# A change to a kernel

A Trainium2 kernel in raw Bass. Each change is traced through the code before it is run; then its result is given, and at the end why.

## The inputs

From the reference program:

~~~python
kernel_name = 'mk_adaln_d1_jaxref_r8_edb1f9'
~~~

The reference program's inputs, by name, type and shape:

~~~text
L0_attn_x: float32 [1, 2048, 256]
L0_attn_A_log: float32 [256, 16]
L0_attn_D_param: float32 [256]
L0_attn_x_proj_w: float32 [160, 256]
L0_attn_dt_proj_w: float32 [256, 128]
L0_attn_dt_proj_b: float32 [256]
L0_ffn_gate_w: float32 [704, 256]
L0_ffn_up_w: float32 [704, 256]
L0_ffn_down_w: float32 [256, 704]
L0_ffn_gate_s: float32 [704]
L0_ffn_up_s: float32 [704]
L0_ffn_down_s: float32 [256]
L0_c: float32 [1, 256]
L0_wmod: float32 [256, 1536]
~~~

## The kernel

This version passes the check below. Parts that the changes do not touch are left out, as marked.

~~~python
import concourse.bass as bass
import concourse.mybir as mybir
from contextlib import ExitStack
F32 = mybir.dt.float32
F32R = mybir.dt.float32r
I32 = mybir.dt.int32
ALU = mybir.AluOpType
ACT = mybir.ActivationFunctionType
P = 128
T = 2048
D = 256
HALVES = D // P
N = 16
R = 128
INTER = 704
FULL = INTER // P
REST = INTER - FULL * P
EPS = 1e-5
CHUNK = [512, 512, 512, 512]
NCH = len(CHUNK)
TOK0 = [sum(CHUNK[:c]) for c in range(NCH)]
NBLK = [s // P for s in CHUNK]
BLK0 = [t // P for t in TOK0]
NPAIR = [b // 2 for b in NBLK]
PAIR0 = [b // 2 for b in BLK0]
UNITS = NCH * N
COL_ALOG = 0
COL_D = COL_ALOG + HALVES * N
COL_DTB = COL_D + HALVES
COL_GS = COL_DTB + HALVES
COL_US = COL_GS + FULL + 1
COL_C = COL_US + FULL
NPACK = COL_C + HALVES
POOL_C = [[3, 5, 7, 9, 11, 13]] + [[1, 3, 5, 7, 9, 11, 13]] * (NCH - 3) + [[1, 3, 5, 6, 7, 10, 13]] + [[1, 2, 4, 5, 7, 8, 10, 12, 13]]
DVE_C = [[n for n in range(N) if n not in at] for at in POOL_C]
CGROUPS = [[at[i:i + 2] for i in range(0, len(at), 2)] for at in POOL_C]
CORDER = [(c, g) for c in range(NCH) for g in range(len(CGROUPS[c]))]
BC_SLOT = 6
PLAN = {
    "vector": [
        (17.5, "K hdn4"), (1.5, "K x2"), (2, "K st0"), (2.5, "K st1"), (2.5, "K agg"), (19, "K out0"), (21, "K out1"),
        (7.5, "K lo0"), (8, "K lo1"), (8, "F clo"), (9.5, "F delta0"), (10.5, "F delta1"),
        (-3, "F st0"), (-3, "F st1"), (-2.5, "F agg"),
        (14.5, "K hdn5"), (15, "K hdn1"), (15.5, "K hdn0"), (16.5, "K hdn2"), (17, "K hdn3"),
    ],
    "gpsimd": [
        (11, "F u"), (-1, "F nmr"), (4, "K nmr"),
    ],
    "scalar": [
        (-1.5, "F rstd"), (0, "F xn0"), (0.5, "F xn1"), (2.5, "F hmod0"), (3, "F hmod1"), (3.5, "K rstd"),
        (4.5, "F abs0"), (4.5, "F zb0"), (5, "F abs1"), (5, "F zb1"), (5, "K xn0"), (5.5, "K xn1"), (6, "F exp0"),
        (6.5, "F exp1"), (7, "K hi0"), (7.5, "K hi1"), (7.5, "F bc"),
        (7.5, "F chi"), (8.5, "F ln0"), (10, "K gate0"), (10.5, "F ln1"), (10.5, "K gate1"), (11.5, "K gate2"),
        (12, "K gate3"), (12.5, "K mixed"), (13, "K gate4"), (13.5, "K silu"),
    ],
    "tensor": [
# ... lines 57 to 62 left out
        (-7, "B 0"), (-5, "B 1"), (-3, "B 2"), (-1, "B 3"), (1, "B 4"), (3, "B 5"), (5, "B 6"), (7, "B 7"),
        (-4, "C 0"), (0, "C 1"), (4, "C 2"), (8, "C 3"),
    ],
}
SECOND_LATER = {"st0": -7, "st1": -7, "agg": -7}
FIRST = {
    "vector": [
        (0, "F st0"), (0, "F st1"), (0, "F agg"), (1, "S xpT"), (4, "S mod"), (4, "S W"), (5, "S diag"),
        (7, "F clo"), (8, "F delta0"), (8, "F u0"), (8, "F drive0"), (9, "F delta1"), (9, "F u1"), (9, "F drive1"),
        (6, "S equal"), (16.5, "S mod2"), (17.5, "S gb"), (20.5, "S wb"), (31, "S same"),
    ],
    "gpsimd": [
        (0, "F nmr"), (25, "S down"),
    ],
    "scalar": [
        (0, "F rstd"), (0, "F xn0"), (0, "F xn1"), (3, "F hmod0"), (3, "F hmod1"), (3, "S hi0"), (3, "S hi1"),
        (4, "F bc"), (4, "F chi"),
        (5, "F abs0"), (5, "F exp0"), (6, "F zb0"), (6, "F ln0"), (6, "F abs1"), (6, "F exp1"), (7, "F zb1"), (7, "F ln1"),
        (16.5, "S same0"), (17.5, "S same1"), (18, "S same2"), (27, "S down0"), (27.5, "S down1"),
        (28, "S down2"), (29, "S down3"), (30, "S down4"), (31, "S down5"),
    ],
    "tensor": [
        (0, "S warm"), (0, "S warm"), (0, "S xpT"), (0, "S mod"), (1, "S W"), (2, "F xT"),
        (2, "S warm"), (2, "F bc"), (3, "F z"), (5, "F sp"), (5, "S brow"), (16, "S mod2"), (17, "S gb"), (18, "S wb"),
        (30, "S same"),
    ],
    "sync": [
        (1, "S x"), (1, "S ffn"), (1, "S wmod"), (6, "F bc"), (20, "S down"), (26, "S xs"),
    ],
}
CLOSING = {
    "vector": [
        (1.5, "K x2"), (1.5, "K st0"), (2, "K st1"), (2, "K agg"), (6.5, "K lo0"), (7, "K lo1"),
        (13, "K hdn5"), (13.5, "K hdn0"), (14, "K hdn1"), (16.5, "K hdn2"), (16.5, "K hdn3"), (16.5, "K hdn4"),
        (18, "K out0"), (18, "K out1"),
    ],
    "gpsimd": [
        (3, "K nmr"),
    ],
    "scalar": [
        (3, "K rstd"), (4.5, "K xn0"), (5, "K xn1"), (6, "K hi0"), (6.5, "K hi1"), (8.5, "K gate0"), (8.5, "K gate1"),
        (9.5, "K gate2"), (10.5, "K gate3"), (10.5, "K gate4"), (11.5, "K mixed"), (12.5, "K silu"),
    ],
    "tensor": [
        (5, "K h2T"), (7, "K gate0"), (7, "K gate1"), (8, "K gate2"), (9, "K gate3"), (9, "K gate4"), (10, "K mixed"),
        (11, "K up0"), (12, "K up1"), (14, "K up2"), (14, "K up3"), (15, "K up4"),
        (17, "K down0"), (17, "K down1"), (17, "K down2"), (17, "K down3"),
    ],
    "sync": [
        (18, "K out0"), (19, "K out1"),
        (-4, "C 0"), (-1, "C 1"), (2, "C 2"), (5, "C 3"), (8, "C 4"),
    ],
}
SPREAD = {
    "vector": [
        (21.5, "K out0"), (24.5, "K out1"),
# ... lines 119 to 128 left out
FINAL = {
# ... lines 130 to 150 left out
SIDE = 3
RING_DECAY = 2
BANKS = SIDE + 1 + RING_DECAY
PLACE = {
    "F xT": (2, 0), "F z": (2, 0), "F bc": 1, "F sp": (2, 2), "K h2T": (2, 0),
    "K gate0": 0, "K gate1": 1, "K gate2": 0, "K gate3": 1, "K gate4": 0, "K mixed": 2,
    "K up0": 1, "K up1": 0, "K up2": 2, "K up3": 0, "K up4": 1, "K down": (1, 1),
    "S xpT": 2, "S W": 2, "S brow": 2, "S mod2": 0, "S gb": 1, "S wb": 1, "S same": 1,
}
PLACE_CLOSING = {
    "K h2T": (0, 1), "K gate0": 2, "K gate1": 0, "K gate2": 1, "K gate3": 2, "K gate4": 0, "K mixed": 1,
    "K up0": 2, "K up1": 0, "K up2": 1, "K up3": 2, "K up4": 0, "K down": (1, 2),
}
PLACE_FINAL = {
    "K h2T": (0, 1), "K gate0": 3, "K up0": 4, "K mixed": 5, "K gate1": 0, "K up1": 2,
    "K gate2": 3, "K up2": 4, "K gate3": 1, "K up3": 0, "K gate4": 2, "K up4": 3, "K down": (5, 4),
}
PLACE_LAST = {"F bc": 3}
PLACE_FIRST = {"F xT": (0, 1), "S mod": 3, "F z": (4, 5), "F bc": 2, "F sp": (0, 1)}
LEAD = 3
ADD_LAG = 3
KEEP_LAG = 1
WARM_UP = 24
KEEP_WARM = 5
RING_DRV = 12
RING_STATE = 4
EQUAL = [(RING_DRV - 3 + i, slice(first, min(first + HALVES * 512, HALVES * 2 * INTER)))
         for i, first in enumerate(range(0, HALVES * 2 * INTER, HALVES * 512))]
GROUP = 2
RING_B = 3
RING_C = 3
FIRST_F = -1
LAST = NCH + 1
def finish(chunk, name):
    if chunk == 0 and name[:4] in ("down", "out0", "out1"):
        return SPREAD
    return FINAL if chunk == NCH - 1 else CLOSING if chunk == NCH - 2 else PLAN
def side_tasks(engine, step, slot):
    for plan in (PLAN, FIRST, SPREAD, CLOSING, FINAL):
        for start, task in plan[engine]:
            kind, name = task.split(" ")
            for later in (0, SECOND_LATER.get(name, 2)) if kind == "F" and plan is PLAN else (0,):
                at = start + later
                if at % N != slot:
                    continue
                if plan is FIRST:
                    chunk = step - FIRST_F - at // N
                    if chunk != 0:
                        continue
                else:
                    chunk = int(step - at // N + {"F": 1, "K": -1, "B": 0, "C": 0}[kind])
                    if not 0 <= chunk < NCH or (kind, chunk) == ("F", 0) or \
                            kind == "F" and (chunk == 1) != (later != 0) or \
                            kind == "K" and plan is not finish(chunk, name):
                        continue
                if kind == "C" and ((plan is CLOSING) != (chunk == NCH - 1) or int(name) >= len(CGROUPS[chunk])):
                    continue
                if name in ("down2", "down3", "out1", "xn1", "st1") and NBLK[chunk] < 4:
                    continue
                yield kind, name, int(chunk)
def add_slot(c, n):
    return min(n + (ADD_LAG if c < NCH - 1 or n < N - 3 else 2), N)
def adds_at(step, slot):
    for c in (step - 1, step):
        for n in range(N):
            if 0 <= c < NCH and c * N + add_slot(c, n) == step * N + slot:
                yield c, n
def lagged(step, slot, lag):
    j = step * N + slot - lag
    return [divmod(j, N)] if 0 <= j < UNITS else []
def bank_uses():
    order, count = {}, [0] * BANKS
    for step in range(FIRST_F, LAST + 1):
        for slot in range(N):
            for kind, name, c in side_tasks("tensor", step, slot):
                key = f"{kind} {name}"
                place = PLACE_FINAL if kind == "K" and c == NCH - 1 else \
                    PLACE_CLOSING if kind == "K" and c == NCH - 2 else PLACE_LAST if (key, c) == ("F bc", NCH - 1) else \
                    PLACE_FIRST if key in PLACE_FIRST and c == 0 \
                    else PLACE
                if key in ("F xT", "F z", "F sp", "K h2T"):
                    uses = [((key, c, h), place[key][h]) for h in range(HALVES)]
                elif name[:4] == "down":
                    blk = int(name[-1])
                    uses = [(("K down", c, blk // 2), place["K down"][blk // 2])] if blk % 2 == 0 else []
                elif name == "warm":
                    uses = []
                else:
                    uses = [((key, c, 0), place[key])]
                for use, bank in uses:
                    order[use] = bank, count[bank]
                    count[bank] += 1
    return order
def adaln_block(nc, x, wmod, pack, down_s, xprojT, dtprojT, gateT, upT, downT, out):
    USE = bank_uses()
    MAXC = max(CHUNK)
    ctx = ExitStack()
    with ctx:
        def sb(name, shape, dtype=F32):
            return ctx.enter_context(nc.sbuf_tensor(name, shape, dtype))
        def psum(name, words=512):
            return ctx.enter_context(nc.psum_tensor(name, [P, words], F32))
        def sem(name):
            return ctx.enter_context(nc.semaphore(name))
# ... lines 255 to 260 left out
        ffn_sb = sb("ffn_sb", [P, HALVES, 2 * INTER])
        ffn_hi = sb("ffn_hi", [P, HALVES, 2 * INTER], F32R)
        same = sb("same", [P, len(EQUAL)])
# ... lines 264 to 269 left out
        A = sb("A", [P, HALVES * N])
# ... lines 271 to 273 left out
        mod = sb("mod", [P, 12])
# ... lines 275 to 280 left out
        wb = sb("wb", [P, 2 * FULL + 1])
# ... lines 282 to 289 left out
        rstd = {k: sb(f"rstd_{k}", [P, 4]) for k in "FK"}
        nmr = {k: sb(f"nmr_{k}", [P, 4]) for k in "FK"}
# ... lines 292 to 298 left out
        brow = [sb(f"brow{i}", [P, GROUP, MAXC]) for i in range(RING_B)]
        crow = [sb(f"crow{i}", [P, GROUP, MAXC]) for i in range(RING_C)]
        drv = [sb(f"drv{i}", [P, HALVES, MAXC]) for i in range(RING_DRV)]
        state = [sb(f"state{i}", [P, HALVES, MAXC]) for i in range(RING_STATE)]
# ... lines 303 to 306 left out
        bc_dram = nc.dram_tensor("bc_dram", (2 * N, T), F32, kind="Internal").ap()
        sums = psum("sums", MAXC // P * D)
        decay = [psum(f"decay{i}")[:, :] for i in range(RING_DECAY)]
        rows_ps = psum("rows_ps")[:, :]
# ... lines 311 to 316 left out
        ffn_loaded = sem("ffn_loaded")
# ... lines 318 to 332 left out
        side_full = [sem(f"side_full{i}") for i in range(BANKS)]
# ... lines 334 to 336 left out
        scan_done = sem("scan_done")
        last_kept = [sem(f"last_kept{i}") for i in range(RING_STATE)]
        prod_dve = sem("prod_dve")
        prod_pool = sem("prod_pool")
        sel_ready = sem("sel_ready")
        row_ready = sem("row_ready")
# ... lines 343 to 370 left out
        out_stored = sem("out_stored")
        def upto_scan(c, n, h):
            return (c * N + n) * HALVES + h + 1
        def upto_drive(c, n):
            return c * N + n
        def upto_added(c, n):
            return c * N + n + 1
        def upto_kept(c, n):
            j = c * N + n
            return last_kept[j % RING_STATE], 16 * (j // RING_STATE + 1)
        def rows_upto(c):
            return sum(map(len, DVE_C[:c]))
        def upto_prod(c, n, h=HALVES - 1):
            if n in POOL_C[c]:
                return prod_pool, sum(map(len, POOL_C[:c])) + POOL_C[c].index(n) + 1
            return prod_dve, (rows_upto(c) + DVE_C[c].index(n)) * HALVES + h + 1
        def u_made(c):
            return (u_ready, c) if c else (first_u_ready, HALVES)
        def c_group(c, n):
            return next((CORDER.index((c, g)), at.index(n)) for g, at in enumerate(CGROUPS[c]) if n in at)
        def side_bank(use):
            i, k = USE[use]
            return side[i], i, k
        def emptied(use):
            i, k = USE[use]
            return side_free[i], k + 1
        def filled(use):
            i, k = USE[use]
            return side_full[i], k + 1
# ... lines 400 to 405 left out
        def flat(tile):
            return tile[:, :, :].rearrange("p k i -> p (k i)")
        def equal_to(to, part):
            return flat(drv[to])[:, 0:part.stop - part.start]
        @block.sync
        def _(sp):
            def load_x(c):
                b0, b1 = BLK0[c], BLK0[c] + NBLK[c]
                sp.dma_start(resid[:, b0:b1, :], x_dram[:, b0:b1, :]).then_inc(x_loaded[c], 16)
            def load_brow(c, g):
                group = (c * N) // GROUP + g
                sp.wait_ge(bc_stored, 16 * (c + 1))
                if group >= RING_B:
                    sp.wait_ge(drive_ready, GROUP * (group - RING_B + 1) - 1)
                skip = 1 if group == 0 else 0
                rows = bc_dram[g * GROUP + skip:(g + 1) * GROUP, TOK0[c]:TOK0[c] + CHUNK[c]]
                sp.dma_start(brow[group % RING_B][:, skip:, 0:CHUNK[c]], rows.partition_broadcast(P))\
                  .then_inc(brow_loaded[group % RING_B], 16)
            def load_crow(c, g):
                at, group = CGROUPS[c][g], CORDER.index((c, g))
                sp.wait_ge(bc_stored, 16 * (c + 1))
                if group >= RING_C:
                    cb, gb = CORDER[group - RING_C]
                    sp.wait_ge(*upto_prod(cb, CGROUPS[cb][gb][-1]))
                rows = bc_dram[N + at[0]:N + at[-1] + 1:max(at[-1] - at[0], 1), TOK0[c]:TOK0[c] + CHUNK[c]]
                sp.dma_start(crow[group % RING_C][:, 0:len(at), 0:CHUNK[c]], rows.partition_broadcast(P))\
                  .then_inc(crow_loaded[group % RING_C], 16)
            def load_more(name):
# ... lines 434 to 442 left out
                elif name == "ffn":
                    for m, w in enumerate((gateT, upT)):
                        w = w.rearrange("(k p) i -> p k i", p=P)
                        whole, rest = m * FULL * P, 2 * FULL * P + m * REST
                        sp.dma_start(ffn_sb[:, :, whole:whole + FULL * P], w[:, :, 0:FULL * P])\
                          .then_inc(ffn_loaded, 16)
                        sp.dma_start(ffn_sb[:, :, rest:rest + REST], w[:, :, FULL * P:]).then_inc(ffn_loaded, 16)
                elif name == "down":
                    sp.dma_start(down_sb[:, 0:FULL, :],
# ... lines 452 to 456 left out
            def keep_last(c, n):
                sp.wait_ge(scan_done, upto_scan(c, n, HALVES - 1))
                sp.dma_start(last[:, n, :], state[(c * N + n) % RING_STATE][:, :, CHUNK[c] - 1],
                             allow_slow_non_contiguous=True).then_inc(upto_kept(c, n)[0], 16)
            for step in steps:
                for slot in range(N):
                    if 0 <= step < NCH - 1:
                        keep_last(step, slot)
                    for kind, name, c in side_tasks("sync", step, slot):
# ... lines 466 to 475 left out
                        elif kind == "K":
                            q = int(name[-1])
                            sp.wait_ge(*emptied(("K down", c, q)))
                            b = BLK0[c] + 2 * q
                            sp.dma_start(out_dram[:, b:b + 2, :], resid[:, b:b + 2, :]).then_inc(out_stored, 16)
            sp.wait_ge(out_stored, 16 * sum(NPAIR))
        @block.gpsimd
        def _(pool):
            nc.gpsimd.memset(ident[:, :], 0.0).then_inc(ident_ready, 1)
            nc.gpsimd.memset(eps[:, :], EPS).then_inc(eps_ready, 1)
            pool.wait_ge(ident_ready, 1)
# ... lines 487 to 526 left out
            def times_c(c, n):
                S, j = CHUNK[c], c * N + n
                group, m = c_group(c, n)
                if m == 0:
                    pool.wait_ge(crow_loaded[group % RING_C], 16 * (group // RING_C + 1))
                row = crow[group % RING_C][:, m, 0:S]
                pool.wait_ge(scan_done, upto_scan(c, n, HALVES - 1))
                nc.gpsimd.tensor_tensor(drv[j % RING_DRV][:, :, 0:S], state[j % RING_STATE][:, :, 0:S],
                                        row.unsqueeze(1).to_broadcast([P, HALVES, S]),
                                        ALU.mult).then_inc(prod_pool, 1)
# ... lines 537 to 681 left out
            def make_decay(c, n, h):
                S, i = CHUNK[c], upto_scan(c, n, h) - 1
                if i >= RING_DECAY:
                    act.wait_ge(scan_done, i - RING_DECAY + 1)
                nc.scalar.activation(decay[i % RING_DECAY][:, 0:S], delta[:, c % 2, h, 0:S], ACT.Exp,
                                     scale=A[:, h * N + n:h * N + n + 1]).then_inc(decay_ready, 1)
# ... lines 688 to 704 left out
        def _(dve):
# ... lines 706 to 723 left out
            def side_work(kind, name, c):
# ... lines 725 to 750 left out
                elif name in ("delta0", "delta1"):
                    h = int(name[5:])
                    src, i, k = side_bank(("F sp", c, h))
                    dve.wait_ge(side_full[i], k + 1)
                    nc.vector.scalar_tensor_tensor(delta[:, c % 2, h, 0:S], src[:, 0:S], gabs[:, h:h + 1],
                                                   delta[:, c % 2, h, 0:S], ALU.mult, ALU.add)\
                      .then_inc(side_free[i], 1)
                elif name in ("u0", "u1"):
                    h = int(name[1:])
                    dve.wait_ge(*emptied(("F sp", c, h)))
                    dve.wait_ge(*emptied(("F xT", c, h)))
                    nc.vector.tensor_tensor(u[:, c % 2, h, 0:S], delta[:, c % 2, h, 0:S],
                                            hmod[:, c % 2, h, 0:S], ALU.mult).then_inc(first_u_ready, 1)
                elif name in ("drive0", "drive1"):
                    h = int(name[5:])
                    src, i, k = side_bank(("S brow", 0, 0))
                    if h == 0:
                        dve.wait_ge(side_full[i], k + 1)
                    dve.wait_ge(first_u_ready, h + 1)
                    nc.vector.tensor_tensor(drv[0][:, h, 0:S], u[:, c % 2, h, 0:S], src[:, 0:S], ALU.mult)\
                      .then_inc(first_drive_ready if h == 0 else side_free[i], 1)
                elif name in ("lo0", "lo1"):
                    h = int(name[2:])
# ... lines 774 to 786 left out
                elif name[:3] == "hdn":
# ... lines 788 to 791 left out
                    else:
                        dve.wait_ge(*emptied((f"K gate{j}", c, 0)))
                    dve.wait_ge(side_full[i], k + 1)
                    nc.vector.scalar_tensor_tensor(gates[:, j, 0:S], src[:, 0:S], wb[:, FULL + j:FULL + j + 1],
                                                   gates[:, j, 0:S], ALU.add, ALU.mult).then_inc(side_free[i], 1)
                elif name[:3] == "out":
                    q = int(name[3:])
                    src, i, k = side_bank(("K down", c, q))
                    dve.wait_ge(side_full[i], k + 1)
                    b = BLK0[c] + 2 * q
                    nc.vector.tensor_tensor(resid[:, b:b + 2, :], resid[:, b:b + 2, :],
                                            src[:, :].rearrange("p (b d) -> p b d", b=2), ALU.add)\
                      .then_inc(side_free[i], 1)
            def times_c(c, n, h):
                S, j = CHUNK[c], c * N + n
                if h == 0:
                    dve.wait_ge(row_ready, rows_upto(c) + DVE_C[c].index(n) + 1)
                dve.wait_ge(scan_done, upto_scan(c, n, h))
                nc.vector.tensor_tensor(drv[j % RING_DRV][:, h, 0:S], state[j % RING_STATE][:, h, 0:S],
                                        rows_ps[:, 0:S], ALU.mult).then_inc(prod_dve, 1)
            def scan(c, n, h):
                S, i, j = CHUNK[c], upto_scan(c, n, h) - 1, c * N + n
                dve.wait_ge(decay_ready, i + 1)
                if j == 0:
                    if h == 0:
                        dve.wait_ge(first_drive_ready, 1)
                    else:
                        dve.wait_ge(*emptied(("S brow", 0, 0)))
                elif h == 0:
                    dve.wait_ge(drive_ready, upto_drive(c, n))
                if h == 0:
                    if c:
                        dve.wait_ge(*upto_kept(c - 1, n))
                    if j >= RING_STATE:
                        cb, nb_ = divmod(j - RING_STATE, N)
                        if nb_ in POOL_C[cb]:
                            dve.wait_ge(*upto_prod(cb, nb_))
                        if cb < NCH - 1:
                            dve.wait_ge(*upto_kept(cb, nb_))
                before = last[:, n, h:h + 1] if c else 0.0
                nc.vector.tensor_tensor_scan(state[j % RING_STATE][:, h, 0:S], decay[i % RING_DECAY][:, 0:S],
                                             drv[j % RING_DRV][:, h, 0:S], before,
                                             ALU.mult, ALU.add).then_inc(scan_done, 1)
            def setup(name):
                if name == "xpT":
                    src, i, k = side_bank(("S xpT", 0, 0))
                    dve.wait_ge(side_full[i], k + 1)
                    nc.vector.tensor_copy(xprojN[:, :], src[:, 0:D]).then_inc(side_free[i], 1)
                elif name == "W":
                    src, i, k = side_bank(("S W", 0, 0))
                    dve.wait_ge(side_full[i], k + 1)
                    for q in range(HALVES):
                        ins = nc.vector.tensor_scalar(W_sb[:, q, :], src[:, q * D:(q + 1) * D], sgn[:, q:q + 1], None,
                                                      ALU.mult)
                    ins.then_inc(side_free[i], 1)
                elif name == "wb":
                    src, i, k = side_bank(("S wb", 0, 0))
                    dve.wait_ge(side_full[i], k + 1)
                    nc.vector.tensor_tensor(wb[:, 0:FULL], src[:, 0:FULL], pack_sb[:, COL_GS:COL_GS + FULL], ALU.mult)
                    nc.vector.tensor_tensor(wb[0:REST, 2 * FULL:], src[0:REST, 2 * FULL:2 * FULL + 1],
                                            pack_sb[0:REST, COL_GS + FULL:COL_GS + FULL + 1], ALU.mult)
                    nc.vector.tensor_copy(wb[REST:P, 2 * FULL:], src[REST:P, 2 * FULL:2 * FULL + 1])
                    nc.vector.tensor_copy(wb[:, FULL:2 * FULL], src[:, FULL:2 * FULL]).then_inc(side_free[i], 1)
                    dve.wait_ge(side_free[i], k + 1)
                elif name == "mod":
                    src, i, k = side_bank(("S mod", 0, 0))
                    dve.wait_ge(side_full[i], k + 1)
                    nc.vector.tensor_copy(mod[:, 0:6], src[:, 0:6]).then_inc(side_free[i], 1)
                    dve.wait_ge(side_free[i], k + 1)
                    nc.vector.tensor_scalar(mod[:, 2:4], mod[:, 2:4], 1.0, None, ALU.add).then_inc(mod_steps, 1)
                    nc.vector.tensor_scalar(sgn[:, :], mod[:, 4:6], 0.0, 2.0, ALU.is_ge, ALU.mult).then_inc(sgn_steps, 1)
                    nc.vector.scalar_tensor_tensor(gabs[:, :], mod[:, 4:6], -1.0, mod[:, 4:6], ALU.mult, ALU.max)
                    dve.wait_ge(sgn_steps, 1)
# ... lines 865 to 891 left out
                elif name == "mod2":
                    src, i, k = side_bank(("S mod2", 0, 0))
                    dve.wait_ge(side_full[i], k + 1)
                    nc.vector.tensor_copy(mod[:, 6:8], src[:, 0:2])
                    nc.vector.tensor_scalar(mod[:, 8:10], src[:, 2:4], 1.0, None, ALU.add)\
                      .then_inc(side_free[i], 1)
                elif name == "gb":
                    src, i, k = side_bank(("S gb", 0, 0))
                    dve.wait_ge(side_full[i], k + 1)
                    nc.vector.tensor_scalar(row_sgn[:, :], src[:, 0:D], 0.0, 2.0, ALU.is_ge, ALU.mult)\
                      .then_inc(clamp_steps, 1)
# ... lines 903 to 912 left out
                elif name == "equal":
                    dve.wait_ge(ffn_hi_ready, HALVES)
                    for to, part in EQUAL:
                        nc.vector.tensor_tensor(equal_to(to, part), flat(ffn_hi)[:, part].bitcast(F32),
                                                flat(ffn_sb)[:, part], ALU.is_equal).then_inc(equal_ready, 1)
                elif name == "same":
                    src, i, k = side_bank(("S same", 0, 0))
                    dve.wait_ge(side_full[i], k + 1)
                    weights = P * HALVES * 2 * INTER
                    nc.vector.tensor_scalar(needs_full[:, :], src[0:1, 0:1], weights - 0.5, None, ALU.is_lt)\
                      .then_inc(side_free[i], 1)
            for step in steps:
                for n in range(N):
                    for h in range(HALVES):
                        if 0 <= step < NCH:
                            scan(step, n, h)
                        for c, m in lagged(step, n, KEEP_LAG):
                            if m in DVE_C[c]:
                                times_c(c, m, h)
                        for task in side_tasks("vector", step, n + h / 2):
                            if task[0] == "S":
                                setup(task[1])
                            else:
                                side_work(*task)
        @block.tensor
        def _(pe):
            def take(use):
                to, i, k = side_bank(use)
                if k:
                    pe.wait_ge(side_free[i], k)
                if i >= SIDE and use[0][0] == "K":
                    pe.wait_ge(scan_done, UNITS * HALVES)
                    pe.wait_ge(prod_dve, rows_upto(NCH) * HALVES)
                return to, side_full[i]
            pe.wait_ge(ident_ready, 2)
            for _ in range(WARM_UP):
                nc.tensor.transpose(decay[RING_DECAY - 1][:, 0:P], ident[:, :], ident[:, :])
            def setup(name):
                if name == "warm":
                    for _ in range(KEEP_WARM):
                        nc.tensor.transpose(decay[RING_DECAY - 1][:, 0:P], ident[:, :], ident[:, :])
                    return
                to, full = take((f"S {name}", 0, 0))
                if name in ("mod", "mod2"):
                    pe.wait_ge(silc_steps, 3)
                    pe.wait_ge(wmod_loaded if name == "mod" else wmod2_loaded, 16)
                    first, cols = (0, 6) if name == "mod" else (6, 4)
                    for col in range(cols):
                        for k in range(HALVES):
                            ins = nc.tensor.matmul(to[:, col:col + 1],
                                                   wmod_sb[:, k, (first + col) * P:(first + col + 1) * P],
                                                   silc[:, k:k + 1], start=k == 0, stop=k == HALVES - 1)
                elif name == "gb":
                    pe.wait_ge(silc_steps, 4)
                    pe.wait_ge(wmod2_loaded, 16)
                    for k in range(HALVES):
                        ins = nc.tensor.matmul(to[:, 0:D], silc_wide[:, k, :], wmod_sb[:, k, 5 * D:6 * D],
                                               start=k == 0, stop=k == HALVES - 1)
                elif name == "brow":
                    pe.wait_ge(*emptied(("F bc", 0, 0)))
                    pe.wait_ge(sel_ready, 1)
                    ins = nc.tensor.matmul(to[:, 0:CHUNK[0]], sel[:, N:N + 1].to_broadcast([2 * 2 * N, P]),
                                           c_parts[:, 0, 0:CHUNK[0]], start=True, stop=True)
                elif name == "xpT":
                    pe.wait_ge(proj_loaded, 32)
                    for k in range(HALVES):
                        ins = nc.tensor.transpose(to[:, k * P:(k + 1) * P], xproj_sb[:, k, 0:R], ident[:, :])
                elif name == "W":
                    pe.wait_ge(*emptied(("S xpT", 0, 0)))
                    pe.wait_ge(proj_loaded, 32)
                    for k in range(HALVES):
                        ins = nc.tensor.matmul(to[:, k * D:(k + 1) * D], xprojN[:, k * P:(k + 1) * P], dtproj_sb[:, :],
                                               start=True, stop=True)
                elif name == "wb":
                    pe.wait_ge(ffn_loaded, 64)
                    pe.wait_ge(*emptied(("S mod2", 0, 0)))
                    for j in range(2 * FULL + 1):
                        for k in range(HALVES):
                            ins = nc.tensor.matmul(to[:, j:j + 1], ffn_sb[:, k, j * P:(j + 1) * P], mod[:, 6 + k:7 + k],
                                                   start=k == 0, stop=k == HALVES - 1)
                elif name == "same":
                    pe.wait_ge(ones_ready, 1)
                    pe.wait_ge(same_ready, len(EQUAL))
                    for k in range(len(EQUAL)):
                        ins = nc.tensor.matmul(to[0:1, 0:1], same[:, k:k + 1], ones[:, :], start=k == 0,
                                               stop=k == len(EQUAL) - 1)
                ins.then_inc(full, 1)
            def product(use, S, M, weights, data):
                to, full = take(use)
                for k in range(HALVES):
                    ins = nc.tensor.matmul(to[0:M, 0:S], weights(k), data(k), start=k == 0, stop=k == HALVES - 1)
                ins.then_inc(full, 1)
            def side_work(kind, name, c, full_weights):
# ... lines 1006 to 1017 left out
                        ins.then_inc(full, 1)
                elif name == "bc":
                    pe.wait_ge(xbc_ready, 1)
                    for h in range(HALVES):
                        pe.wait_ge(*emptied(("F xT", c, h)))
                    if c == NCH - 1:
                        before = max(n for n in DVE_C[c - 1] if n < BC_SLOT)
                        pe.wait_ge(*upto_prod(c - 1, before))
                    product(("F bc", c, 0), S, 2 * N, lambda k: xbc_sb[:, k, :], lambda k: hmod[:, c % 2, k, 0:S])
                elif name == "z":
                    pe.wait_ge(*emptied(("S W", 0, 0)))
                    for h in range(HALVES):
                        pe.wait_ge(*emptied(("F xT", c, h)))
                    for h in range(HALVES):
                        product(("F z", c, h), S, P, lambda k: W_sb[:, k, h * P:(h + 1) * P],
                                lambda k: hmod[:, c % 2, k, 0:S])
                elif name == "sp":
                    return
                elif name == "mixed" or name[:4] == "gate" or name[:2] == "up":
                    j = 2 * FULL if name == "mixed" else int(name[4:]) if name[0] == "g" else FULL + int(name[2:])
                    tile = slice(j * P, (j + 1) * P)
                    pe.wait_ge(h2_hi_ready, HALVES * (c + 1))
                    to, full = take((f"K {name}", c, 0))
                    for part in (h2_hi, h2_lo):
                        for k in range(HALVES):
                            if part is h2_lo:
                                pe.wait_ge(*emptied(("K h2T", c, k)))
                            if full_weights:
                                weights, data = ffn_sb[:, k, tile], part[:, k, 0:S].bitcast(F32)
# ... lines 1047 to 1051 left out
                elif name[:4] == "down" and c == NCH - 1:
# ... lines 1053 to 1055 left out
                    for j in (FULL, *range(FULL)):
# ... lines 1057 to 1059 left out
                        else:
                            pe.wait_ge(*emptied((f"K up{j}", c, 0)))
                        for b in range(2):
                            rows = slice((2 * pair + b) * P, (2 * pair + b + 1) * P)
# ... lines 1064 to 1067 left out
                elif name[:4] == "down":
                    b = int(name[4:])
                    if b == 0:
                        pe.wait_ge(down_scaled, 2 + FULL + 1)
                        pe.wait_ge(*emptied((f"K up{FULL - 1}", c, 0)))
                        pe.wait_ge(*hdn5_of(c))
                    to, i, k = side_bank(("K down", c, b // 2))
# ... lines 1075 to 1078 left out
                    for j in range(FULL):
                        nc.tensor.matmul(to, gates[:, j, rows], down_sb[:, j, :], start=j == 0, stop=False)
                    ins = nc.tensor.matmul(to, gates[REST:P, FULL, rows], down_sb[REST:P, FULL, :],
                                           start=False, stop=True)
                    if b % 2:
                        ins.then_inc(side_full[i], 1)
            def hdn5_of(c):
                return emptied(("K mixed", c, 0))
            def spread_row(c, n):
                S, before = CHUNK[c], (rows_upto(c) + DVE_C[c].index(n)) * HALVES
                if n == DVE_C[c][0]:
                    pe.wait_ge(*emptied(("F bc", c, 0)))
                if c == 0 and n == DVE_C[c][0]:
                    pe.wait_ge(sel_ready, 1)
                if before:
                    pe.wait_ge(prod_dve, before)
                if c == NCH - 2 and n >= BC_SLOT:
                    pe.wait_ge(*emptied(("F bc", c + 1, 0)))
                nc.tensor.matmul(rows_ps[:, 0:S], sel[:, n:n + 1].to_broadcast([2 * 2 * N, P]), c_parts[:, c % 2, 0:S],
                                 start=True, stop=True).then_inc(row_ready, 1)
            def add_dterm(c):
                pe.wait_ge(diag_ready, 1)
                for h in range(HALVES):
                    pe.wait_ge(*emptied(("F xT", c, h)))
                if c:
                    pe.wait_ge(x2_ready, c)
                for b in range(NBLK[c]):
                    for h in range(HALVES):
                        ins = nc.tensor.matmul(sums[:, b * D + h * P:b * D + (h + 1) * P],
                                               hmod[:, c % 2, h, b * P:(b + 1) * P], diag_D[:, h, :],
                                               start=b % 2 == 0 and h == 0, stop=False)
                ins.then_inc(dterm_done, 1)
            def add_state(c, n):
                j = c * N + n
                if n == 0:
                    add_dterm(c)
                pe.wait_ge(*upto_prod(c, n))
                of = drv[j % RING_DRV]
                for b in range(NBLK[c]):
                    for h in range(HALVES):
                        ins = nc.tensor.matmul(sums[:, b * D + h * P:b * D + (h + 1) * P],
                                               of[:, h, b * P:(b + 1) * P], ident[:, :], is_transpose=True,
                                               start=False, stop=n == N - 1 and b % 2 == 1 and h == HALVES - 1)
                ins.then_inc(added, 1)
            def run_step(step, full_weights):
                for n in range(N):
                    spread = 0 <= step < NCH and n in DVE_C[step]
                    follows = spread and (n - 1) % N in DVE_C[step - (n == 0)]
                    if spread and not follows:
                        spread_row(step, n)
                    for task in side_tasks("tensor", step, n):
                        side_work(*task, full_weights)
                    ending = step == NCH - 1 and n == N - 1
                    if spread and follows and not ending:
                        spread_row(step, n)
                    for c, m in adds_at(step, n):
                        add_state(c, m)
                    if ending:
                        spread_row(step, n)
            run_step(FIRST_F, True)
            run_step(0, True)
            pe.wait_ge(*emptied(("S same", 0, 0)))
            flag = pe.value_load(needs_full[0:1, 0:1], min_val=0, max_val=1)
            with pe.If(flag == 0):
                for step in range(1, LAST + 1):
                    run_step(step, False)
            with pe.Else():
                for step in range(1, LAST + 1):
                    run_step(step, True)
def kernel(L0_attn_x, L0_attn_A_log, L0_attn_D_param, L0_attn_x_proj_w, L0_attn_dt_proj_w, L0_attn_dt_proj_b,
# ... lines 1149 to 1152 left out
    def cols(v):
        return np.asarray(v).reshape(-1, P).T
# ... lines 1155 to 1175 left out
    args = [nc.dram_tensor(f"in_{k}", v.shape, mybir.dt.from_np(v.dtype), kind="ExternalInput").ap()
            for k, v in arrays.items()]
    out = nc.dram_tensor("out_0", (T, D), F32, kind="ExternalOutput").ap()
# ... lines 1179 to 1182 left out
~~~

## The check

Each version is built for the chip and then run in the instruction-level simulator with its race detector on. The run must end, and the outputs must be finite and agree with the reference within bounds. A version can fail by a data race, a semaphore race, a deadlock, NaN or inf, wrong values, a read of memory that it has not written, or a refusal by the build. The simulator fills memory that was never written with NaN and refuses most reads of bytes that still belong to an earlier tile.

## Change 1, to the kernel above

~~~diff
--- before.py
+++ after.py
@@ -31,7 +31,7 @@
 COL_US = COL_GS + FULL + 1
 COL_C = COL_US + FULL
 NPACK = COL_C + HALVES
-POOL_C = [[3, 5, 7, 9, 11, 13]] + [[1, 3, 5, 7, 9, 11, 13]] * (NCH - 3) + [[1, 3, 5, 6, 7, 10, 13]] + [[1, 2, 4, 5, 7, 8, 10, 12, 13]]
+POOL_C = [[4, 6, 9, 11, 13]] + [[1, 3, 5, 7, 9, 11, 13]] * (NCH - 3) + [[1, 3, 5, 6, 7, 10, 13]] + [[1, 2, 4, 5, 7, 8, 10, 12, 13, 14]]
 DVE_C = [[n for n in range(N) if n not in at] for at in POOL_C]
 CGROUPS = [[at[i:i + 2] for i in range(0, len(at), 2)] for at in POOL_C]
 CORDER = [(c, g) for c in range(NCH) for g in range(len(CGROUPS[c]))]
@@ -44,7 +44,7 @@
         (14.5, "K hdn5"), (15, "K hdn1"), (15.5, "K hdn0"), (16.5, "K hdn2"), (17, "K hdn3"),
     ],
     "gpsimd": [
-        (11, "F u"), (-1, "F nmr"), (4, "K nmr"),
+        (11, "F u"), (-2, "F nmr"), (4, "K nmr"),
     ],
     "scalar": [
         (-1.5, "F rstd"), (0, "F xn0"), (0.5, "F xn1"), (2.5, "F hmod0"), (3, "F hmod1"), (3.5, "K rstd"),
@@ -69,44 +69,56 @@
     "vector": [
         (0, "F st0"), (0, "F st1"), (0, "F agg"), (1, "S xpT"), (4, "S mod"), (4, "S W"), (5, "S diag"),
         (7, "F clo"), (8, "F delta0"), (8, "F u0"), (8, "F drive0"), (9, "F delta1"), (9, "F u1"), (9, "F drive1"),
-        (6, "S equal"), (16.5, "S mod2"), (17.5, "S gb"), (20.5, "S wb"), (31, "S same"),
+        (6, "S equal"), (16.5, "S mod2"), (17.5, "S gb"), (22.5, "S wb"), (31, "S same"),
     ],
     "gpsimd": [
         (0, "F nmr"), (25, "S down"),
     ],
     "scalar": [
         (0, "F rstd"), (0, "F xn0"), (0, "F xn1"), (3, "F hmod0"), (3, "F hmod1"), (3, "S hi0"), (3, "S hi1"),
-        (4, "F bc"), (4, "F chi"),
-        (5, "F abs0"), (5, "F exp0"), (6, "F zb0"), (6, "F ln0"), (6, "F abs1"), (6, "F exp1"), (7, "F zb1"), (7, "F ln1"),
+        (4, "F abs0"), (4, "F exp0"), (4, "F zb0"), (5, "F bc"), (5, "F chi"), (6, "F ln0"), (6, "F abs1"), (6, "F exp1"), (7, "F zb1"), (7, "F ln1"),
         (16.5, "S same0"), (17.5, "S same1"), (18, "S same2"), (27, "S down0"), (27.5, "S down1"),
         (28, "S down2"), (29, "S down3"), (30, "S down4"), (31, "S down5"),
     ],
     "tensor": [
-        (0, "S warm"), (0, "S warm"), (0, "S xpT"), (0, "S mod"), (1, "S W"), (2, "F xT"),
-        (2, "S warm"), (2, "F bc"), (3, "F z"), (5, "F sp"), (5, "S brow"), (16, "S mod2"), (17, "S gb"), (18, "S wb"),
+        (0, "S warm"), (0, "S warm"), (0, "S xpT"), (0, "S mod"), (1, "F xT"), (1, "S W"),
+        (2, "F z0"), (2, "F bc"), (3, "F z1"), (5, "F sp"), (5, "S brow"), (16, "S mod2"), (17, "S gb"), (18, "S wb0"), (19, "S wb1"), (20, "S wb2"),
         (30, "S same"),
     ],
     "sync": [
         (1, "S x"), (1, "S ffn"), (1, "S wmod"), (6, "F bc"), (20, "S down"), (26, "S xs"),
+    ],
+}
+LATER = {
+    "vector": [
+        (19, "K out0"), (22, "K out1"),
+    ],
+    "gpsimd": [],
+    "scalar": [],
+    "tensor": [
+        (18, "K down0"), (18, "K down1"), (21, "K down2"), (21, "K down3"),
+    ],
+    "sync": [
+        (19, "K out0"), (23, "K out1"),
     ],
 }
 CLOSING = {
     "vector": [
-        (1.5, "K x2"), (1.5, "K st0"), (2, "K st1"), (2, "K agg"), (6.5, "K lo0"), (7, "K lo1"),
-        (13, "K hdn5"), (13.5, "K hdn0"), (14, "K hdn1"), (16.5, "K hdn2"), (16.5, "K hdn3"), (16.5, "K hdn4"),
+        (1.5, "K x2"), (1.5, "K st0"), (2, "K st1"), (2, "K agg"), (5.5, "K lo0"), (6, "K lo1"),
+        (11.5, "K hdn5"), (11.5, "K hdn0"), (12, "K hdn1"), (12.5, "K hdn2"), (13, "K hdn3"), (13, "K hdn4"),
         (18, "K out0"), (18, "K out1"),
     ],
     "gpsimd": [
         (3, "K nmr"),
     ],
     "scalar": [
-        (3, "K rstd"), (4.5, "K xn0"), (5, "K xn1"), (6, "K hi0"), (6.5, "K hi1"), (8.5, "K gate0"), (8.5, "K gate1"),
-        (9.5, "K gate2"), (10.5, "K gate3"), (10.5, "K gate4"), (11.5, "K mixed"), (12.5, "K silu"),
+        (3, "K rstd"), (3.5, "K xn0"), (4, "K xn1"), (5, "K hi0"), (5.5, "K hi1"), (7.5, "K gate0"), (7.5, "K gate1"),
+        (8.5, "K gate2"), (8.5, "K gate3"), (9, "K gate4"), (9.5, "K mixed"), (10.5, "K silu"),
     ],
     "tensor": [
-        (5, "K h2T"), (7, "K gate0"), (7, "K gate1"), (8, "K gate2"), (9, "K gate3"), (9, "K gate4"), (10, "K mixed"),
-        (11, "K up0"), (12, "K up1"), (14, "K up2"), (14, "K up3"), (15, "K up4"),
-        (17, "K down0"), (17, "K down1"), (17, "K down2"), (17, "K down3"),
+        (4, "K h2T"), (6, "K gate0"), (6, "K gate1"), (7, "K gate2"), (7, "K gate3"), (8, "K gate4"), (8, "K mixed"),
+        (9, "K up0"), (10, "K up1"), (12, "K up2"), (12, "K up3"), (12, "K up4"),
+        (14, "K down0"), (14, "K down1"), (17, "K down2"), (17, "K down3"),
     ],
     "sync": [
         (18, "K out0"), (19, "K out1"),
@@ -158,8 +170,8 @@
     "S xpT": 2, "S W": 2, "S brow": 2, "S mod2": 0, "S gb": 1, "S wb": 1, "S same": 1,
 }
 PLACE_CLOSING = {
-    "K h2T": (0, 1), "K gate0": 2, "K gate1": 0, "K gate2": 1, "K gate3": 2, "K gate4": 0, "K mixed": 1,
-    "K up0": 2, "K up1": 0, "K up2": 1, "K up3": 2, "K up4": 0, "K down": (1, 2),
+    "K h2T": (0, 2), "K gate0": 0, "K gate1": 2, "K gate2": 1, "K gate3": 0, "K gate4": 2, "K mixed": 1,
+    "K up0": 0, "K up1": 2, "K up2": 1, "K up3": 0, "K up4": 2, "K down": (1, 2),
 }
 PLACE_FINAL = {
     "K h2T": (0, 1), "K gate0": 3, "K up0": 4, "K mixed": 5, "K gate1": 0, "K up1": 2,
@@ -170,6 +182,7 @@
 LEAD = 3
 ADD_LAG = 3
 KEEP_LAG = 1
+WB_PARTS = [range(0, 4), range(4, 8), range(8, 2 * FULL + 1)]
 WARM_UP = 24
 KEEP_WARM = 5
 RING_DRV = 12
@@ -182,11 +195,11 @@
 FIRST_F = -1
 LAST = NCH + 1
 def finish(chunk, name):
-    if chunk == 0 and name[:4] in ("down", "out0", "out1"):
-        return SPREAD
+    if chunk < NCH - 2 and name[:4] in ("down", "out0", "out1"):
+        return SPREAD if chunk == 0 else LATER
     return FINAL if chunk == NCH - 1 else CLOSING if chunk == NCH - 2 else PLAN
 def side_tasks(engine, step, slot):
-    for plan in (PLAN, FIRST, SPREAD, CLOSING, FINAL):
+    for plan in (PLAN, FIRST, SPREAD, LATER, CLOSING, FINAL):
         for start, task in plan[engine]:
             kind, name = task.split(" ")
             for later in (0, SECOND_LATER.get(name, 2)) if kind == "F" and plan is PLAN else (0,):
@@ -233,8 +246,12 @@
                 elif name[:4] == "down":
                     blk = int(name[-1])
                     uses = [(("K down", c, blk // 2), place["K down"][blk // 2])] if blk % 2 == 0 else []
-                elif name == "warm":
+                elif name in ("warm", "wb1", "wb2"):
                     uses = []
+                elif name == "wb0":
+                    uses = [(("S wb", c, 0), place["S wb"])]
+                elif name in ("z0", "z1"):
+                    uses = [(("F z", c, int(name[1])), PLACE_FIRST["F z"][int(name[1])])]
                 else:
                     uses = [((key, c, 0), place[key])]
                 for use, bank in uses:
@@ -380,10 +397,10 @@
             return last_kept[j % RING_STATE], 16 * (j // RING_STATE + 1)
         def rows_upto(c):
             return sum(map(len, DVE_C[:c]))
-        def upto_prod(c, n, h=HALVES - 1):
+        def upto_prod(c, n):
             if n in POOL_C[c]:
                 return prod_pool, sum(map(len, POOL_C[:c])) + POOL_C[c].index(n) + 1
-            return prod_dve, (rows_upto(c) + DVE_C[c].index(n)) * HALVES + h + 1
+            return prod_dve, rows_upto(c) + DVE_C[c].index(n) + 1
         def u_made(c):
             return (u_ready, c) if c else (first_u_ready, HALVES)
         def c_group(c, n):
@@ -802,13 +819,13 @@
                     nc.vector.tensor_tensor(resid[:, b:b + 2, :], resid[:, b:b + 2, :],
                                             src[:, :].rearrange("p (b d) -> p b d", b=2), ALU.add)\
                       .then_inc(side_free[i], 1)
-            def times_c(c, n, h):
+            def times_c(c, n):
                 S, j = CHUNK[c], c * N + n
-                if h == 0:
-                    dve.wait_ge(row_ready, rows_upto(c) + DVE_C[c].index(n) + 1)
-                dve.wait_ge(scan_done, upto_scan(c, n, h))
-                nc.vector.tensor_tensor(drv[j % RING_DRV][:, h, 0:S], state[j % RING_STATE][:, h, 0:S],
-                                        rows_ps[:, 0:S], ALU.mult).then_inc(prod_dve, 1)
+                dve.wait_ge(row_ready, rows_upto(c) + DVE_C[c].index(n) + 1)
+                dve.wait_ge(scan_done, upto_scan(c, n, HALVES - 1))
+                nc.vector.tensor_tensor(drv[j % RING_DRV][:, :, 0:S], state[j % RING_STATE][:, :, 0:S],
+                                        rows_ps[:, 0:S].unsqueeze(1).to_broadcast([P, HALVES, S]),
+                                        ALU.mult).then_inc(prod_dve, 1)
             def scan(c, n, h):
                 S, i, j = CHUNK[c], upto_scan(c, n, h) - 1, c * N + n
                 dve.wait_ge(decay_ready, i + 1)
@@ -926,9 +943,9 @@
                     for h in range(HALVES):
                         if 0 <= step < NCH:
                             scan(step, n, h)
-                        for c, m in lagged(step, n, KEEP_LAG):
+                        for c, m in lagged(step, n, KEEP_LAG) if h == 0 else ():
                             if m in DVE_C[c]:
-                                times_c(c, m, h)
+                                times_c(c, m)
                         for task in side_tasks("vector", step, n + h / 2):
                             if task[0] == "S":
                                 setup(task[1])
@@ -942,15 +959,30 @@
                     pe.wait_ge(side_free[i], k)
                 if i >= SIDE and use[0][0] == "K":
                     pe.wait_ge(scan_done, UNITS * HALVES)
-                    pe.wait_ge(prod_dve, rows_upto(NCH) * HALVES)
+                    pe.wait_ge(prod_dve, rows_upto(NCH))
                 return to, side_full[i]
             pe.wait_ge(ident_ready, 2)
             for _ in range(WARM_UP):
                 nc.tensor.transpose(decay[RING_DECAY - 1][:, 0:P], ident[:, :], ident[:, :])
+            def wb_part(part):
+                if part == 0:
+                    take(("S wb", 0, 0))
+                    pe.wait_ge(ffn_loaded, 64)
+                    pe.wait_ge(*emptied(("S mod2", 0, 0)))
+                to, i, k = side_bank(("S wb", 0, 0))
+                for j in WB_PARTS[part]:
+                    for k in range(HALVES):
+                        ins = nc.tensor.matmul(to[:, j:j + 1], ffn_sb[:, k, j * P:(j + 1) * P], mod[:, 6 + k:7 + k],
+                                               start=k == 0, stop=k == HALVES - 1)
+                if part == len(WB_PARTS) - 1:
+                    ins.then_inc(side_full[i], 1)
             def setup(name):
                 if name == "warm":
                     for _ in range(KEEP_WARM):
                         nc.tensor.transpose(decay[RING_DECAY - 1][:, 0:P], ident[:, :], ident[:, :])
+                    return
+                if name[:2] == "wb":
+                    wb_part(int(name[2:]))
                     return
                 to, full = take((f"S {name}", 0, 0))
                 if name in ("mod", "mod2"):
@@ -983,13 +1015,6 @@
                     for k in range(HALVES):
                         ins = nc.tensor.matmul(to[:, k * D:(k + 1) * D], xprojN[:, k * P:(k + 1) * P], dtproj_sb[:, :],
                                                start=True, stop=True)
-                elif name == "wb":
-                    pe.wait_ge(ffn_loaded, 64)
-                    pe.wait_ge(*emptied(("S mod2", 0, 0)))
-                    for j in range(2 * FULL + 1):
-                        for k in range(HALVES):
-                            ins = nc.tensor.matmul(to[:, j:j + 1], ffn_sb[:, k, j * P:(j + 1) * P], mod[:, 6 + k:7 + k],
-                                                   start=k == 0, stop=k == HALVES - 1)
                 elif name == "same":
                     pe.wait_ge(ones_ready, 1)
                     pe.wait_ge(same_ready, len(EQUAL))
@@ -1024,11 +1049,11 @@
                         before = max(n for n in DVE_C[c - 1] if n < BC_SLOT)
                         pe.wait_ge(*upto_prod(c - 1, before))
                     product(("F bc", c, 0), S, 2 * N, lambda k: xbc_sb[:, k, :], lambda k: hmod[:, c % 2, k, 0:S])
-                elif name == "z":
+                elif name in ("z", "z0", "z1"):
                     pe.wait_ge(*emptied(("S W", 0, 0)))
                     for h in range(HALVES):
                         pe.wait_ge(*emptied(("F xT", c, h)))
-                    for h in range(HALVES):
+                    for h in range(HALVES) if name == "z" else (int(name[1]),):
                         product(("F z", c, h), S, P, lambda k: W_sb[:, k, h * P:(h + 1) * P],
                                 lambda k: hmod[:, c % 2, k, 0:S])
                 elif name == "sp":
@@ -1085,7 +1110,7 @@
             def hdn5_of(c):
                 return emptied(("K mixed", c, 0))
             def spread_row(c, n):
-                S, before = CHUNK[c], (rows_upto(c) + DVE_C[c].index(n)) * HALVES
+                S, before = CHUNK[c], rows_upto(c) + DVE_C[c].index(n)
                 if n == DVE_C[c][0]:
                     pe.wait_ge(*emptied(("F bc", c, 0)))
                 if c == 0 and n == DVE_C[c][0]:
@@ -1133,7 +1158,7 @@
                         spread_row(step, n)
                     for c, m in adds_at(step, n):
                         add_state(c, m)
-                    if ending:
+                    if ending and follows:
                         spread_row(step, n)
             run_step(FIRST_F, True)
             run_step(0, True)
~~~

### Trace

1. The diff, hunk by hunk.
   - `POOL_C`: chunk 0 becomes [4,6,9,11,13] and chunk 3 gains 14. This moves `DVE_C`, `CGROUPS`, the crow groups and the counts of `prod_pool` and `prod_dve`.
   - `F nmr` on gpsimd moves from -1 to -2.
   - FIRST: DVE `S wb` moves to 22.5, and ACT order becomes abs0, exp0, zb0 before bc, chi. On PE, xT goes before W, z is split into z0 and z1, wb into wb0..2, and one warm goes.
   - LATER is new, for down/out of chunk 1. CLOSING is pulled earlier, and `PLACE_CLOSING` and `bank_uses` change.
   - `upto_prod` and `times_c` do both halves in one instruction, so `prod_dve` counts one per row; `take` and `spread_row` are rescaled.
   - `wb_part` replaces the wb branch, and the last hunk is `if ending and follows`.
   - Partly left out: drive, kernel, load_more, setup, side_work. Nothing is assumed about a hidden use of `prod_dve`.

2. Crow groups. Chunk 0 gives [4,6],[9,11],[13]; chunks 1 and 2 give four groups each; chunk 3 gives [1,2],[4,5],[7,8],[10,12],[13,14]. Totals are 3, 4, 4, 5, as before, so ring indices do not shift. Slice for [4,6]: `bc_dram[20:23:2]`, rows 20 and 22. For [13]: step `max(0,1)`=1. For [13,14]: rows 29, 30, two entries in a `GROUP`-wide tile.

3. Do the crow loads on SP block a product they feed? Group 3 (chunk 1, `C 0`, step 0 slot 12) waits for product (0,6), group 4 for (0,11), group 5 for (0,13). Group 14 waits for (3,2) and group 15 for (3,5), at step 3 slots 5 and 8. Each awaited product uses an older group, so no circle forms.

4. Merged `times_c`. It writes `drv[j % RING_DRV][:, :, 0:S]` from SBUF `state` and from `rows_ps[:, 0:S].unsqueeze(1).to_broadcast([P, HALVES, S])`. Is the operand legal? Only one tensor input is in PSUM; the Trainium skill's PSUM page allows VectorE one. Partition dim 0 stays 128 and later dims only step along the row. The SBUF/fp32 output matches Pool's form.

5. Are both halves of state ready? At slot n the DVE issues scan(n,0), then `times_c(c, n-1)` with `scan_done` at `upto_scan(c, n-1, 1)`. Both scans of n-1 were issued at slot n-1, so the wait is met by earlier work. The row comes from `spread_row(n-1)`, issued in PE slot n-1. State slot reuse: scan(j) follows `times_c(j-4)`, issued at slot j-3 on the same DVE queue, and the decay that scan(j) waits for was made behind a `scan_done` wait on scan(j-1, 0), issued after that product; for Pool rows scan waits `upto_prod`.

6. Counts of `prod_dve`. `upto_prod` gives `rows_upto(c) + index + 1`. `spread_row` waits `rows_upto(c) + index`, the products of every earlier row, so `rows_ps` is not overwritten while read. For `take`, `rows_upto(NCH)`: DVE_C sizes are 11, 9, 9, 6, sum 35, and the last, (3,15), is issued at step 4 slot 0 (64-1=63). All printed users are rescaled, and the removed `h` argument has no printed caller.

7. The last row. `DVE_C[3]` = [0,3,6,9,11,15]. At step 3, n=15: spread true, `follows` = 14 in DVE_C[3], false. The first branch spreads the row; at the end `ending and follows` is false, so it is spread once. Without that edit there would be two spreads and `row_ready` would run over; the edit closes it. At step 0, n=0, `DVE_C[-1]` is chunk 3's list, which holds 15, so `follows` is still true.

8. Adds of (3,13) fall at slot 15, (3,14) and (3,15) at step 4 slot 0, in n order; `stop` stays on n=15. Pool's product 14 needs crow group 15, loaded at slot 8 (step 3).

9. FIRST on PE. Bank order: xpT bank 2 k=0, mod bank 3, xT banks 0,1 k=0, W bank 2 k=1, z0 bank 4, bc bank 2 k=2, z1 bank 5, sp banks 0,1 k=1, brow bank 2 k=3. Both z names key to ("F z", 0, h), the key `product` uses. Circle? xT needs xn, from DVE st/agg at slot 0. W needs DVE xpT, slot 1. z0 needs W emptied (DVE slot 4, after mod) and xT emptied by hmod work at ACT slot 3. None of these waits on z0 or bc.

10. ACT then does abs0, exp0, zb0 on z0 before bc. PE also issues z0 before bc, so the orders match. ln0, abs1 need z1, issued after bc without needing ACT's bc. DVE clo at 7 comes before drive0 at 8, and PE's brow waits F bc emptied, so brow can be filled. Bank 5: the remaining warms are earlier on PE, whose writes land in issue order per the Trainium skill's PSUM page.

11. `wb_part`. Part 0 takes bank 1 after gb (DVE 1.5, PE slot 2), with the `ffn_loaded` and mod2 waits kept. Parts cover j 0..3, 4..7, 8..10, total 11. `k` is shadowed in the loop but only `i` is used after. Does a start flag spoil an earlier column? It clears bits, not data, and each column's two matmuls are adjacent. Only the last part increments `side_full`, and DVE reads at step 0 slot 6.5, after PE slot 4. DVE needs row 5 at most there. The next taker of bank 1 waits `side_free`.

12. `F nmr` at -2. Chunk 2: Pool step 0 slot 14, DVE agg at slot 13.5, ACT rstd at slot 14.5. Should Pool wait for rstd, does ACT then need Pool slot 14? The scans ACT would need at that slot are about 13, using products up to 9 and drives up to 13, which Pool's LEAD of 3 places earlier. Chunk 1's nmr is at step 0 slot 0, with agg at step -1 slot 6.5. The nmr lines are left out, but no circle shows.

13. LATER serves chunk 1 only, in step 3: down0/1 PE slot 2, out0 DVE slot 3, down2/3 slot 5, out1 slot 6, SP stores slots 3 and 7. Both pairs use bank 1. hdn4 of chunk 1 runs at DVE slot 1.5, for which only up3, up4 and row (3,0) from PE slot 0 are needed. Chunk 2's h2T at slot 4 takes banks 0 and 2, so it does not need out1.

14. Is `gates` overwritten by chunk 2 while down2/3 still read? ACT's gate0 at slot 7.5 needs the gate0 product that PE issues at slot 6, after the downs; PE matmuls complete in program order, as the tensor-engine page states. Ordered.

15. CLOSING circle check, step 3.
   - gate0 bank 0 needs h2T emptied (hi 5, 5.5; lo 5.5, 6). gate2 bank 1 needs out1 (DVE 6).
   - gate3 bank 0 needs gate0 emptied (ACT 7.5). mixed bank 1 needs gate2 (ACT 8.5).
   - up0 needs gate3, up1 needs gate4 (ACT 9). up2 needs mixed, at the latest hdn5 (DVE 11.5). up3 needs hdn0 (11.5).
   - up4 bank 2 needs hdn1 (DVE 12.0), which needs row 11, spread at PE slot 11. hdn2..4 need ups from PE slot 12.
   - down0 at slot 14 needs hdn4 (13).
   
   No DVE task here needs a PE task that follows its own waiter.

16. Chunk 2's pair 0 fills bank 1 at slot 14 and pair 1 bank 2 at step 4 slot 1; out0 and out1 stay at 18. FINAL takes wait for those through `side_free`, as the bank counts order them.

17. Forecast: no fault found on the printed lines. The riskiest new access is the two-half DVE product reading `rows_ps`, closed by `pe.wait_ge(prod_dve, before)` with the rescaled `before` and by the `row_ready` wait. The tightest order is up4 behind hdn1 at slot 12, which resolves. A pass is expected, with remaining doubt in left-out lines.

Verdict before the run: it passes the check (chance of passing: 88 in 100).

### Result

The version passed the check. It also gave the right result on a Trainium2 chip.

## Why change 1 passed

A near version failed with a data race:

~~~text
PsumBankConflict: PSUM bank conflict (core 0): DVE READ(rows_ps) and the earlier PE WRITE(rows_ps) both use PSUM bank 4, partitions 0-31, and nothing orders them: the earlier instruction is PE instruction #922 and engine DVE is only synchronized with PE instructions through #905.
Prior Instruction I-3384 :  PE Matmult wait:S[prod_dve]>=34 out=[dt.float32@rows_ps_set:[[512, 128], [1, 512]]] in=[dt.float32r@c_parts_set+512:[[1024, 64], [1, 512]], dt.float32r@sel_set+15:[[17, 64], [0, 128]]] start_tensor_calc=True stop_tensor_calc=True tile_size=(64, 128) tile_position=(0, 0)  update:S[row_ready]++1
[cut]
~~~

From that version to this one:

~~~diff
--- before.py
+++ after.py
@@ -1159,5 +1159,5 @@
                     for c, m in adds_at(step, n):
                         add_state(c, m)
-                    if ending:
+                    if ending and follows:
                         spread_row(step, n)
             run_step(FIRST_F, True)
~~~

The break could most easily come at the last row. With 14 in chunk 3's Pool list, `DVE_C[3]` is [0,3,6,9,11,15]. At n=15 `follows` is therefore false, and `if spread and not follows` spreads row 15. The `if ending and follows` guard stops a second spread there.

With plain `if ending`, `spread_row(3, 15)` runs twice. Both matmuls wait for `prod_dve` at 29+5=34, which the message prints as `wait:S[prod_dve]>=34`, with `sel` column 15 as operand. DVE's product waits only for `row_ready` 35, the first spread, so its read of `rows_ps` can meet the second write. The read is likely the product of (3,15), since the message does not name it. Between the spreads come the adds of (3,12) and (3,13), 2×8=16 transposes, which fits #905 and #922 exactly.

The old kernel kept 14 on DVE, so `follows` was true at n=15 and only the final call spread the row. In this version `times_c` holds one `row_ready` wait for both halves, and `before` counts one per row, so each spread waits for every earlier product. The deciding rule is the PSUM page's: two engines must not use one bank and quadrant at once. The message agrees.

The trace in hindsight. The forecast was right. Step 7 decided it: `follows` is false at n=15, so the row is spread once. Its warning that otherwise there would be "two spreads" is what the near run shows, reported as a PSUM bank conflict. Step 6's sizes 11, 9, 9, 6 and sum 35 recount correctly and agree with the printed 34.

Step 10's "ln0, abs1 need z1" rests on left-out lines, and for ln0 it is doubtful. Step 12's account of Pool waiting for rstd and of LEAD is a guess over left-out lines. The pass settles, for the simulator, the doubts about circular waits in steps 9 to 16; the stated chip run gave the right result too.

To carry over. When a row list is changed in a schedule that issues the last item in a special branch, evaluate every branch condition at that last item and count how often the item is issued. A second write to a PSUM bank and quadrant that another engine reads must be ordered against that read, and a wait that counts only earlier products does not do that.
